# A change to a kernel

A Trainium2 kernel in raw Bass. Each change is traced through the code before it is run; then its result is given, and at the end why.

## The inputs

From the reference program:

~~~python
kernel_name = 'mk_prb_d1_jaxref_r2_07ff84'
_drawn_inputs = setup_inputs
def setup_inputs(seed: int=0):
    np.random.seed(seed)
    _w = jnp.asarray
    def _L0_attn_setup():
        import jax, jax.numpy as jnp
        import numpy as np
        N_HEAD = 16
        Q_DIM = 64
        V_DIM = 64
        WINDOW = 129
        DIL = 1
        key = jax.random.key(seed)
        ks = jax.random.split(key, 9)
        B, N, E = (1, 1024, 512)
        s = 0.02
        return {'x': jax.random.normal(ks[0], (B, N, E), jnp.float32), 'Wq': jax.random.normal(ks[1], (E, N_HEAD * Q_DIM), jnp.float32) * s, 'bq': jax.random.normal(ks[2], (N_HEAD * Q_DIM,), jnp.float32) * s, 'Wk': jax.random.normal(ks[3], (E, N_HEAD * Q_DIM), jnp.float32) * s, 'bk': jax.random.normal(ks[4], (N_HEAD * Q_DIM,), jnp.float32) * s, 'Wv': jax.random.normal(ks[5], (E, N_HEAD * V_DIM), jnp.float32) * s, 'bv': jax.random.normal(ks[6], (N_HEAD * V_DIM,), jnp.float32) * s, 'Wo': jax.random.normal(ks[7], (N_HEAD * V_DIM, E), jnp.float32) * s, 'bo': jax.random.normal(ks[8], (E,), jnp.float32) * s}
    _L0_attn_in = _L0_attn_setup()
    def _L0_ffn_setup():
        import jax, jax.numpy as jnp
        import numpy as np
        D_MODEL = 512
        M = 64
        INNER = 16
        key = jax.random.key(seed)
        ks = jax.random.split(key, 9)
        def init(k, shape, fan_in):
            bound = 1.0 / np.sqrt(fan_in)
            return jax.random.uniform(k, shape, jnp.float32, -bound, bound)
        x = jax.random.normal(ks[0], (16, 2048, D_MODEL), dtype=jnp.float32)
        Win = init(ks[1], (D_MODEL, M), D_MODEL)
        bin_ = init(ks[2], (M,), D_MODEL)
        W1 = init(ks[3], (M, INNER), 1)
        b1 = init(ks[4], (M, INNER), 1)
        W2 = init(ks[5], (M, INNER), INNER)
        b2 = init(ks[6], (M,), INNER)
        Wout = init(ks[7], (M, D_MODEL), M)
        bout = init(ks[8], (D_MODEL,), M)
        return {'x': x, 'Win': Win, 'bin_': bin_, 'W1': W1, 'b1': b1, 'W2': W2, 'b2': b2, 'Wout': Wout, 'bout': bout}
    _L0_ffn_in = _L0_ffn_setup()
    _d = {'L0_attn_x': _L0_attn_in['x'], 'L0_attn_Wq': _L0_attn_in['Wq'], 'L0_attn_bq': _L0_attn_in['bq'], 'L0_attn_Wk': _L0_attn_in['Wk'], 'L0_attn_bk': _L0_attn_in['bk'], 'L0_attn_Wv': _L0_attn_in['Wv'], 'L0_attn_bv': _L0_attn_in['bv'], 'L0_attn_Wo': _L0_attn_in['Wo'], 'L0_attn_bo': _L0_attn_in['bo'], 'L0_ffn_Win': _L0_ffn_in['Win'], 'L0_ffn_bin_': _L0_ffn_in['bin_'], 'L0_ffn_W1': _L0_ffn_in['W1'], 'L0_ffn_b1': _L0_ffn_in['b1'], 'L0_ffn_W2': _L0_ffn_in['W2'], 'L0_ffn_b2': _L0_ffn_in['b2'], 'L0_ffn_Wout': _L0_ffn_in['Wout'], 'L0_ffn_bout': _L0_ffn_in['bout']}
    _x0 = _d['L0_attn_x']
    _d['L0_attn_x'] = jax.random.normal(jax.random.fold_in(jax.random.key(seed), 1), (8, 1024, 512), dtype=_x0.dtype)
    del _x0
    return _d
def setup_inputs(seed=0):
    import zlib
    import numpy as np
    out = dict(_drawn_inputs(seed))
    spreads = {}
    factors = {'L0_attn_bq': 25.596,
     'L0_attn_bk': 41.617,
     'L0_attn_bv': 4.228,
     'L0_attn_bo': 3.025,
     'L0_ffn_bin_': 8.0}
    for name, (base, spread) in spreads.items():
        noise = np.random.default_rng([zlib.crc32(name.encode()), seed]).standard_normal(out[name].shape)
        drawn = base * np.exp(spread * noise) if base else spread * noise
        out[name] = jnp.asarray(drawn.astype(out[name].dtype))
    for name, factor in factors.items():
        out[name] = (out[name] * factor).astype(out[name].dtype)
    return out
~~~

## The kernel

This version passes the check below. Parts that the changes do not touch are left out, as marked.

~~~python
from contextlib import ExitStack
import concourse.bass as bass
from concourse import mybir
F32 = mybir.dt.float32
F32R = mybir.dt.float32r
F16 = mybir.dt.float16
AXIS_X = mybir.AxisListType.X
ALU = mybir.AluOpType
ACT = mybir.ActivationFunctionType
P = 128
def band_attention_ffn(nc, x, Wq, bq, Wk, bk, Wv, bv, Wo, bo, Win, bin_, W1, b1, W2, b2, Wout, bout, out):
    B, N, E = x.shape
    HD = Wq.shape[1]
    D = 64
    PAIRS = HD // P
    M, INNER = W1.shape
    T = N // P
    KC = E // P
    HALF = 64
    WIN = 2 * P
    LINE = N // 2
# ... lines 22 to 26 left out
    with ExitStack() as ctx:
        def sb(name, shape, dt=F32):
            return ctx.enter_context(nc.sbuf_tensor(name, shape, dt))
        def bank(name):
            return ctx.enter_context(nc.psum_tensor(name, [P, 512], F32))
        def sem(name):
            return ctx.enter_context(nc.semaphore(name))
# ... lines 34 to 39 left out
        ffn_g_parts = [sb(f"ffn_g_{part}", [P, LINE], F32R) for part in ("hi", "lo")]
        xT = [sb(f"xT_{part}", [P, KC, N], F16) for part in ("hi", "lo")]
        w_raw = sb("w_raw", [P, 2, 3, KC, P])
        w_split = sb("w_split", [P, 3, 2, KC, P], F16)
        w = [w_split[:, :, part] for part in range(2)]
        wo_raw = sb("wo_raw", [P, 2, E])
        wo_split = sb("wo_split", [P, 2, E], F16)
        wo = [wo_split[:, part] for part in range(2)]
        w_kept = nc.dram_tensor("w_kept", [PAIRS, P, 3, 2, KC, P], F16, kind="Internal").ap()
        wo_kept = nc.dram_tensor("wo_kept", [PAIRS, P, 2, E], F16, kind="Internal").ap()
# ... lines 50 to 56 stand in the diff
        o_sum = [sb(f"o_sum{i}", [P, LINE]) for i in range(2)]
        oT = [sb(f"oT_{part}", [P, N], F16) for part in ("hi", "lo")]
        mask = sb("mask", [P, WIN])
        ident = sb("ident", [P, P])
# ... lines 61 to 64 left out
        bias_scaled = sb("bias_scaled", [P, 3, PAIRS])
        top, top_used, top_inv, top_dif = sb("top", [P, 5]), sb("top_used", [P, 5]), sb("top_inv", [P, 5]), sb("top_dif", [P, 5])
        w_scale, win_scale, win_unit = sb("w_scale", [P, PAIRS + 2, 4]), sb("win_scale", [P, 1]), sb("win_unit", [P, 2])
        unit_s, unit_o = sb("unit_s", [P, PAIRS]), sb("unit_o", [P, PAIRS])
        unit_part = sb("unit_part", [P, 2])
# ... lines 70 to 76 stand in the diff
        ffn_bin = sb("ffn_bin", [P, 1])
        w1c, b1c, w2c = sb("w1c", [P, INNER]), sb("b1c", [P, INNER]), sb("w2c", [P, INNER])
        b2c = sb("b2c", [P, 1])
        stats = sb("stats", [P, T, 6])
        mean_var = sb("mean_var", [P, T, 2])
        minus_half, var_eps = sb("minus_half", [P, T]), sb("var_eps", [P, T])
# ... lines 83 to 93 stand in the diff
        XT_BANK = (6, 7, 4, 5, 0, 1, 4, 5)
        FIRST_XT_BANK = (4, 5, 0, 2)
        FFN_IN_BANK = (6, 7)
        FFN_OUT_BANK = ((6, 3), (0, 1), (6, 7), (6, 3))
        BIAS_BANK = 1
        TOP_BANK, LAST_TOP_BANK, FIRST_TOP_BANK, TOP_COLUMN = 1, 3, (1, 6), 32
        WARM_UP = 28
        bias_rows_in, win_in, const_in = sem("bias_rows_in"), sem("win_in"), sem("const_in")
        bias_T, bias_in = sem("bias_T"), sem("bias_in")
        x_quarter = [sem(f"x_quarter_{i}") for i in range(4)]
        x_in = [sem(f"x_in_{i}") for i in range(2)]
        wo_in = [sem(f"wo_in_{s}") for s in range(2)]
        w_in = [[sem(f"w_in_{s}{p}") for p in range(2)] for s in "vqk"]
        w_got, wo_got = [sem(f"w_got_{s}") for s in "vqk"], sem("wo_got")
        stored = [sem(f"stored_{i}") for i in range(2)]
        pool_set, dve_set, win_ready, wout_ready = sem("pool_set"), sem("dve_set"), sem("win_ready"), sem("wout_ready")
        ident_set, mask_set, bias_sum = sem("ident_set"), sem("mask_set"), sem("bias_sum")
        ln_stats, ln_agg, ln_eps = sem("ln_stats"), sem("ln_agg"), sem("ln_eps")
        ln_rstd, ln_shift = sem("ln_rstd"), sem("ln_shift")
        xn_ready, xn_first = sem("xn_ready"), sem("xn_first")
# ... lines 114 to 122 stand in the diff
        l_scaled = sem("l_scaled")
        w_top = [sem(f"w_top_{s}") for s in ("v", "q", "k", "o", "win")]
        top_sum, top_ready, root_ready, top_split = sem("top_sum"), sem("top_ready"), sem("root_ready"), sem("top_split")
        win_top_sum, win_top_ready, win_root_ready = sem("win_top_sum"), sem("win_top_ready"), sem("win_root_ready")
        win_top_split, w_scaled, win_scaled = sem("win_top_split"), sem("w_scaled"), sem("win_scaled")
        ones_set, bias_squares = sem("ones_set"), sem("bias_squares")
        bias_ready, unit_s_ready, unit_o_ready = sem("bias_ready"), sem("unit_s_ready"), sem("unit_o_ready")
        win_unit_ready = sem("win_unit_ready")
        normed, p_hi, p_lo = sem("normed"), sem("p_hi"), sem("p_lo")
        pT_in = [sem(f"pT_in_{half}") for half in range(2)]
        pv_done, o_summed, oT_hi, oT_lo = (sem(s) for s in ("pv_done", "o_summed", "oT_hi", "oT_lo"))
        out_done, out_added = sem("out_done"), sem("out_added")
        bias_added = sem("bias_added")
        ffn_in, ffn_half, ffn_s_in = sem("ffn_in"), sem("ffn_half"), sem("ffn_s_in")
        ffn_relu, ffn_acc, ffn_g_hi, ffn_g_lo = sem("ffn_relu"), sem("ffn_acc"), sem("ffn_g_hi"), sem("ffn_g_lo")
        ffn_out, ffn_added = sem("ffn_out"), sem("ffn_added")
        hi, lo = 0, 1
        PASSES = [(hi, hi), (hi, lo), (lo, hi)]
        V_, Q_, K_ = 0, 1, 2
# ... lines 142 to 180 left out
        def _(sp):
            def load_raw(i, pair):
                sp.dma_start(w_raw[:, pair % 2, i], w_d[i][pair]).then_inc(w_in[i][pair % 2], 16)
            def keep_weights(n, i, pair):
                sp.wait_ge(w_lo[i], n + 1)
                sp.dma_start(w_kept[pair][:, i], w_split[:, i]).then_inc(w_got[i], 16)
            def load_kept(n, i, pair):
                used, count = ((v_proj, 2 * n + 2), (qk_proj, 4 * n + 3), (qk_proj, 4 * n + 4))[i]
                sp.wait_ge(used, count)
                sp.dma_start(w_split[:, i], w_kept[pair][:, i]).then_inc(w_got[i], 16)
            def load_output_raw(pair):
                if pair > 1:
                    sp.wait_ge(wo_lo, pair - 1)
                sp.dma_start(wo_raw[:, pair % 2], wo_d[pair]).then_inc(wo_in[pair % 2], 16)
            def keep_output(n, pair):
                sp.wait_ge(wo_lo, n)
                sp.dma_start(wo_kept[pair], wo_split[:]).then_inc(wo_got, 16)
            def load_output_kept(n, pair):
                sp.wait_ge(out_done, T * (n - 1))
                sp.wait_ge(wo_got, 16 * (n - 1))
                sp.dma_start(wo_split[:], wo_kept[pair]).then_inc(wo_got, 16)
            def transpose_weights(j, half, h, part):
                u = 2 * half + h
                if 2 * j - 1 + half > 0:
                    sp.wait_ge(pv_done, 2 * j - 1 + half)
                sp.wait_ge((p_hi, p_lo)[part], 4 * j + u + 1)
# ... lines 207 to 212 stand in the diff
                sp.dma_start(out_d[b][:, tiles], acc[:, b % 2, tiles]).then_inc(stored[half], 16)
            def load_x(b, half):
                if b - 1 > 0:
                    sp.wait_ge(stored[half], 16 * (b - 1))
                tiles = slice(4 * half, 4 * half + 4)
                sp.dma_start(acc[:, b % 2, tiles], x_d[b][:, tiles]).then_inc(x_in[half], 16)
            def load_network(u):
                rows = slice(u * M, u * M + M)
                sp.dma_start(ffn_bin[rows], bin_.rearrange("(m o) -> m o", o=1)).then_inc(const_in, 16)
                for dst, src in ((w1c, W1), (b1c, b1), (w2c, W2)):
                    sp.dma_start(dst[rows], src).then_inc(const_in, 16)
                sp.dma_start(b2c[rows], b2.rearrange("(m o) -> m o", o=1)).then_inc(const_in, 16)
                sp.dma_start(wout_raw[rows], Wout).then_inc(const_in, 16)
            for i in range(4):
                sp.dma_start(acc[:, 0, 2 * i:2 * i + 2], x_d[0][:, 2 * i:2 * i + 2]).then_inc(x_quarter[i], 16)
                if i == 1:
                    for m in (Q_, K_, V_):
                        load_raw(m, 0)
            sp.dma_start(win_raw[:], Win.rearrange("(k p) m -> p k m", p=P)).then_inc(win_in, 16)
            load_network(0)
            load_network(1)
            sp.dma_start(bias_row[:], bo.rearrange("(o e) -> o e", o=1).broadcast_to([P, E])).then_inc(const_in, 16)
            sp.dma_start(bias_2[:], bout.rearrange("(o e) -> o e", o=1).broadcast_to([P, E])).then_inc(const_in, 16)
# ... lines 236 to 238 left out
            def step(n, b, k, proj=True, attend=True, out_proj=True, split=False, split_next=False, last=False):
# ... lines 240 to 249 left out
                def first_kept(i):
                    sp.wait_ge(w_got[i], 16 * (n + 1))
# ... lines 252 to 262 left out
                if attend:
                    transpose_weights(j, 0, 0, hi)
                    transpose_weights(j, 0, 0, lo)
                    transpose_weights(j, 0, 1, hi)
                if k == 1 and b > 0 and proj:
                    store(b - 1, 0)
                if proj:
                    next_weights(V_)
                if attend:
                    transpose_weights(j, 1, 0, hi)
                    transpose_weights(j, 0, 1, lo)
                if proj:
                    next_weights(Q_)
                if attend:
                    transpose_weights(j, 1, 1, hi)
                if proj:
                    next_weights(K_)
                if n == PAIRS - 1:
                    first_kept(V_)
                    first_kept(Q_)
# ... lines 283 to 288 stand in the diff
            for t in range(T):
                sp.wait_ge(out_added, (B - 1) * PAIRS * T + (PAIRS - 1) * T + t + 1)
                sp.dma_start(out_d[B - 1][:, t], acc[:, (B - 1) % 2, t]).then_inc(stored[t // 4], 16)
            for half in range(2):
                sp.wait_ge(stored[half], 16 * (B + 3))
            for half in range(2):
                sp.wait_ge(x_in[half], 16 * (B - 1))
        @block.gpsimd
        def _(pool):
            pool.memset(ident[:], 0.0).then_inc(pool_set, 1)
# ... lines 299 to 301 left out
            pool.affine_select(out=ident[:], in_=ident[:], compare_op=ALU.not_equal, fill=1.0, base=0,
# ... lines 303 to 306 left out
            def inverse_root(cols, ready, count, done):
                pool.wait_ge(ready, count)
# ... lines 309 to 322 left out
            pool.tensor_tensor(bias_row[:], bias_row[:], bias_2[:], ALU.add).then_inc(bias_sum, 1)
            pool.wait_ge(bias_sum, 1)
            def step(n, b, k, proj=True, attend=True, out_proj=True, last=False, **_):
                j, o = n - 1, n - 2
                def normalise_weights(half):
                    pool.wait_ge(norm_ready, 2 * j + half + 1)
                    for h in range(2):
                        for t in tiles_of(half):
                            c = column(t // 2, h, t % 2)
                            pool.tensor_scalar(probs[:, h, t], probs[:, h, t], inv_l[:, c:c + 1], neg_e[:, c:c + 1],
                                               ALU.mult, ALU.add).then_inc(normed, 1)
                def output_low(half):
                    cols = slice(half * LINE, half * LINE + LINE)
                    pool.wait_ge(oT_hi, 2 * o + half + 1)
                    pool.wait_ge(o_summed, 2 * o + half + 1)
                    pool.tensor_tensor(oT[lo][:, cols], o_sum[half][:], oT[hi][:, cols], ALU.subtract) \
                        .then_inc(oT_lo, 1)
                def weights_low(half, h):
                    pool.wait_ge(p_hi, 4 * j + 2 * half + h + 1)
                    for t in tiles_of(half):
                        last = pool.tensor_tensor(p_split[lo][:, h, t], probs[:, h, t], p_split[hi][:, h, t],
                                                  ALU.subtract)
                    last.then_inc(p_lo, 1)
# ... lines 346 to 380 left out
        def _(act):
# ... lines 382 to 400 left out
            def split_high(n, i):
# ... lines 402 to 406 left out
                act.activation(w[hi][:, i], w_raw[:, n % 2, i], ACT.Identity, scale=w_scale[:, n, i:i + 1]).then_inc(w_hi[i], 1)
            def split_output_high(pair):
# ... lines 409 to 412 left out
                act.activation(wo[hi][:], wo_raw[:, pair % 2], ACT.Identity, scale=w_scale[:, pair + 2, 3:4]).then_inc(wo_hi, 1)
# ... lines 414 to 428 left out
            act.activation(bias_qkv[:, V_].rearrange("p h o -> p (h o)"), ps[BIAS_BANK][:, 0:PAIRS],
                           ACT.Copy, scale=X_SCALE * V_SCALE).then_inc(bias_in, 1)
            act.activation(bias_qkv[:, Q_:].rearrange("p i h o -> p (i h o)"),
                           ps[BIAS_BANK][:, PAIRS:3 * PAIRS], ACT.Copy, scale=X_SCALE).then_inc(bias_in, 1)
# ... lines 433 to 450 left out
            def step(n, b, k, proj=True, attend=True, out_proj=True, split_next=False, last=False, **_):
# ... lines 452 to 461 left out
                def gather(half):
                    rows, other = (slice(0, M), slice(M, P)) if half == 0 else (slice(M, P), slice(0, M))
# ... lines 464 to 468 left out
                    act.activation(ffn_part[rows], ps[FFN_IN_BANK[half]][other], ACT.Identity, bias=ffn_bin[rows],
                                   scale=win_unit[rows, 1:2]).then_inc(ffn_half, 1)
                def relu(q):
                    if q == 0:
                        act.wait_ge(ffn_s_in, 2 * b + 2)
                    if INNER * b + q - 1 > 0:
                        act.wait_ge(ffn_acc, INNER * b + q - 1)
                    act.activation(ffn_h[q % 2], ffn_s, ACT.Relu, bias=b1c[:, q:q + 1], scale=w1c[:, q:q + 1]) \
                        .then_inc(ffn_relu, 1)
                def network_high():
                    act.wait_ge(ffn_acc, INNER * b + INNER)
# ... lines 480 to 485 stand in the diff
                                       accum_out=v_sums[:, 0:1]).then_inc(v_in, 1)
                    else:
                        act.activation(vT[:, HALF + LINE:N], src[:, 0:LINE - HALF], ACT.Identity, scale=V_SCALE,
                                       accum_out=v_sums[:, 1:2])
                        act.activation(vT[:, 0:HALF], src[:, LINE - HALF:LINE], ACT.Identity, scale=V_SCALE,
                                       accum_out=v_sums[:, 2:3]).then_inc(v_in, 1)
                def qk_high(s):
                    dst, half = (qT[hi][:] if s % 2 == 0 else kT[hi][:, HALF:HALF + N]), s // 2
                    act.wait_ge(qk_proj, 4 * n + s + 1)
                    if s == 0 and attend:
                        act.wait_ge(scored, 4 * j + 4)
                    if n < PAIRS:
                        act.wait_ge(bias_ready, k + 1)
                    act.activation(dst[:, half * LINE:half * LINE + LINE], ps[QK_BANK[s]][:], ACT.Identity,
                                   bias=bias_scaled[:, Q_ + s % 2, k:k + 1]).then_inc(qk_hi, 1)
                def weights_high(half, h):
# ... lines 502 to 505 left out
                    act.activation(p_split[hi][:, h, tiles], probs[:, h, tiles], ACT.Copy).then_inc(p_hi, 1)
                def weighted_sums(half):
                    src, cols = ps[PV_BANK[half]], slice(half * LINE, half * LINE + LINE)
                    act.wait_ge(pv_done, 2 * o + half + 1)
                    act.wait_ge(v_back_ready, o + 1)
                    if T * (o - 1) + 4 * half + 4 > 0:
                        act.wait_ge(out_done, T * (o - 1) + 4 * half + 4)
                    act.activation(oT[hi][:, cols], src[:], ACT.Identity, bias=v_back[:, o % 2:o % 2 + 1],
                                   scale=1.0 / P_SCALE).then_inc(oT_hi, 1)
                    if 2 * o - 1 + half > 0:
# ... lines 516 to 525 stand in the diff
                    if ffn and 1 <= k <= 4:
                        relu(4 * k - 4 + i)
                if attend and n <= PAIRS:
                    output_top(j)
                if split_next and attend:
                    for i in (Q_, K_, V_):
# ... lines 532 to 535 left out
                if out_proj:
                    weighted_sums(0)
                if attend:
# ... lines 539 to 560 left out
                if out_proj:
# ... lines 562 to 564 left out
                if attend:
                    weights_high(0, 1)
                if ln_next and k == 6:
# ... lines 568 to 572 left out
                if ln_next and k == 7:
                    x_high(b + 1, 0)
                if ffn and k == 0:
                    gather(0)
                hidden_high(2)
                if split_next:
# ... lines 579 to 584 stand in the diff
                    qk_high(2)
                if split_next:
                    split_high(n + 1, Q_)
                hidden_high(3)
                if attend:
                    weights_high(1, 1)
                if ln_next and k == 7:
                    x_high(b + 1, 2)
                    x_high(b + 1, 3)
                if ffn and k == 0:
                    gather(1)
                if proj:
# ... lines 597 to 605 stand in the diff
                if ln_next and k == 6:
                    normalise(b + 1, 4)
                    normalise(b + 1, 5)
                if ln_next and k == 7:
                    normalise(b + 1, 6)
                    normalise(b + 1, 7)
                if attend and n <= PAIRS:
# ... lines 613 to 615 left out
        def _(dve):
            for part in (hi, lo):
                dve.memset(f32(kT[part][:, 0:HALF]), 0.0).then_inc(dve_set, 1)
                dve.memset(f32(kT[part][:, HALF + N:]), 0.0).then_inc(dve_set, 1)
            def statistics(b, t):
                if b > 0 and t % 4 == 0:
                    dve.wait_ge(x_in[t // 4], 16 * b)
                elif b == 0 and t % 2 == 0:
                    dve.wait_ge(x_quarter[t // 2], 16)
                dve.bn_stats(stats[:, t], acc[:, b % 2, t]).then_inc(ln_stats, 1)
            def mean_and_variance(tiles, seen, done):
                dve.wait_ge(ln_stats, seen)
                for t in tiles:
                    last = dve.bn_aggr(mean_var[:, t], stats[:, t])
                last.then_inc(ln_agg, 1)
# ... lines 631 to 634 left out
            def shift_rows(cols, done):
                dve.wait_ge(ln_rstd, done)
                dve.scalar_tensor_tensor(shift[:, cols], mean_var[:, cols, 0], -1.0, rstd[:, cols],
                                         ALU.mult, ALU.mult).then_inc(ln_shift, 1)
# ... lines 639 to 642 left out
            def x_low(b, i):
# ... lines 644 to 646 left out
                dve.tensor_tensor(xT[lo][:, c, cols], ps[xT_bank(b, i)][:], xT[hi][:, c, cols], ALU.subtract) \
                    .then_inc(xT_lo, 1)
            def read_tops(cols, bank, done, count, ready):
                dve.wait_ge(done, count)
                dve.tensor_scalar(top_used[:, cols], ps[bank][:, TOP_COLUMN + cols.start:TOP_COLUMN + cols.stop],
                                  W_TOP ** -2, (W_FLOOR / W_TOP) ** 2, ALU.mult, ALU.max).then_inc(ready, 1)
            def power_of_two(cols, scale, split, ready, count):
                dve.scalar_tensor_tensor(top_dif[:, cols], top_inv[:, cols], ONE_BIT, top_inv[:, cols],
                                         ALU.mult, ALU.subtract).then_inc(split, 1)
                dve.wait_ge(split, count)
                dve.scalar_tensor_tensor(scale, top_inv[:, cols], ONE_BIT, top_dif[:, cols],
                                         ALU.mult, ALU.subtract).then_inc(ready, 1)
# ... lines 659 to 666 left out
            def output_unit(pair):
                dve.wait_ge(w_scaled, output_scales_of(pair))
                dve.scalar_tensor_tensor(unit_part[:, 1:2], w_scale[:, pair, V_:V_ + 1], X_SCALE * V_SCALE,
                                         w_scale[:, pair + 2, 3:4], ALU.mult, ALU.mult).then_inc(unit_o_ready, 1)
                dve.wait_ge(unit_o_ready, 2 * pair + 1)
                dve.reciprocal(unit_o[:, pair:pair + 1], unit_part[:, 1:2]).then_inc(unit_o_ready, 1)
            def biases_and_unit(pair):
                dve.wait_ge(w_scaled, scales_of(pair))
                dve.tensor_tensor(bias_scaled[:, :, pair], bias_qkv[:, :, pair, 0], w_scale[:, pair, 0:3], ALU.mult) \
                    .then_inc(bias_ready, 1)
                dve.scalar_tensor_tensor(unit_part[:, 0:1], w_scale[:, pair, Q_:Q_ + 1], X_SCALE ** 2,
                                         w_scale[:, pair, K_:K_ + 1], ALU.mult, ALU.mult).then_inc(unit_s_ready, 1)
# ... lines 679 to 731 left out
            def step(n, b, k, proj=True, attend=True, out_proj=True, split_next=False, last=False, **_):
                j, o = n - 1, n - 2
                def mask_scores(tp):
# ... lines 735 to 751 left out
                    dve.tensor_scalar(neg_max[:, cols], row_max[:, cols], -1.0, None, ALU.mult).then_inc(max_ready, 1)
                def denominators(half):
                    cols = slice(T * half, T * half + T)
                    dve.wait_ge(exp_done, 4 * j + 2 * half + 2)
                    dve.scalar_tensor_tensor(row_l[:, cols], e0[:, cols], float(N - WIN), row_sum[:, cols],
                                             ALU.mult, ALU.add).then_inc(l_ready, 1)
                    dve.wait_ge(l_ready, 2 * j + half + 1)
                    dve.tensor_scalar(row_s[:, cols], row_l[:, cols], 1.0 / P_SCALE, None, ALU.mult).then_inc(l_scaled, 1)
# ... lines 760 to 762 left out
                    dve.scalar_tensor_tensor(neg_e[:, cols], e0[:, cols], -1.0, inv_l[:, cols],
                                             ALU.mult, ALU.mult).then_inc(norm_ready, 1)
                def add_output(t, pair=o):
# ... lines 766 to 772 left out
                    if kp == 6 and bp < B and t in (4, 5, 6):
                        dve.wait_ge(ffn_added, T * bp + 2 * (t - 4) + 2)
                    if kp == 7 and bp < B and t in (3, 7):
                        dve.wait_ge(ffn_added, T * bp + (7 if t == 3 else 8))
                    dve.scalar_tensor_tensor(acc[:, parity, t], ps[OUT_BANK[t]][:],
                                             unit_o[:, pair % PAIRS:pair % PAIRS + 1], acc[:, parity, t],
                                             ALU.mult, ALU.add).then_inc(out_added, 1)
                def network_line(half):
                    rows = slice(half * M, half * M + M)
                    dve.wait_ge(ffn_half, 2 * b + half + 1)
                    dve.scalar_tensor_tensor(ffn_s[rows], ps[FFN_IN_BANK[half]][rows], win_unit[rows, 1:2],
                                             ffn_part[rows], ALU.mult, ALU.add).then_inc(ffn_s_in, 1)
                def hidden(q):
# ... lines 786 to 788 left out
                    if q == 0:
                        dve.tensor_scalar(ffn_g, ffn_h[0], w2c[:, 0:1], b2c[:], ALU.mult, ALU.add).then_inc(ffn_acc, 1)
# ... lines 791 to 794 left out
                def network_low():
                    dve.wait_ge(ffn_g_hi, b + 1)
                    dve.tensor_tensor(ffn_g_parts[lo][:], ffn_g, f32(ffn_g_parts[hi][:]), ALU.subtract) \
                        .then_inc(ffn_g_lo, 1)
                def add_network(p):
                    dve.wait_ge(ffn_out, 4 * b + p + 1)
                    dve.wait_ge(out_added, T * o + (p + 1 if k == 6 else 0))
                    dve.wait_ge(bias_added, T * b + T)
                    for h in range(2):
                        t = p + 4 * h
                        dve.tensor_tensor(acc[:, b % 2, t], ps[FFN_OUT_BANK[p][h]][:], acc[:, b % 2, t], ALU.add) \
                            .then_inc(ffn_added, 1)
                def qk_low(s):
                    half = s // 2
                    part = [(qT[p][:] if s % 2 == 0 else kT[p][:, HALF:HALF + N])[:, half * LINE:half * LINE + LINE]
                            for p in (hi, lo)]
                    dve.wait_ge(qk_hi, 4 * n + s + 1)
                    if n < PAIRS:
# ... lines 813 to 832 stand in the diff
                    if ffn and 1 <= k <= 4:
                        hidden(4 * k - 4 + i)
                def row_statistics(i):
                    if ln_next and k in (3, 4):
                        statistics(b + 1, 4 * k - 12 + i)
                if attend:
# ... lines 839 to 844 left out
                if attend:
# ... lines 846 to 869 left out
                if attend:
# ... lines 871 to 873 left out
                if out_proj:
# ... lines 875 to 879 left out
                if out_proj:
# ... lines 881 to 883 left out
                if out_proj:
                    add_output(3)
                if ln_next and k == 7:
                    x_low(b + 1, 0)
# ... lines 888 to 894 stand in the diff
                    split_low(n + 1, V_)
                if ln_next and k == 7:
                    x_low(b + 1, 1)
# ... lines 898 to 904 left out
                if out_proj:
# ... lines 906 to 909 left out
                if ln_next and k == 7:
# ... lines 911 to 916 left out
                    read_tops(tops_of_step(n), LAST_TOP_BANK, top_sum, scaled_in(n), top_ready)
                if proj:
                    qk_low(3)
# ... lines 920 to 933 stand in the diff
                if n == PAIRS:
                    step_scales(n)
                if n == 0:
                    split_network_out()
                if not proj and not attend:
# ... lines 939 to 942 left out
        def _(pe):
            def transpose_tile(b, i, t):
                c = i % KC
                return pe.transpose(ps[xT_bank(b, i)][:, t % 4 * P:t % 4 * P + P], xn[:, t, c * P:c * P + P], ident[:])
            def transpose_x(b, i):
                wait_for_rows(pe, b, i // KC)
                for t in tiles_of(i // KC):
                    last = transpose_tile(b, i, t)
                last.then_inc(xT_done, 1)
            def sum_tops(cols, bank, pair, done):
                out = ps[bank][:, TOP_COLUMN + cols.start:TOP_COLUMN + cols.stop]
                weights = cols.start < 3
                last = pe.matmul(out, ones[:], top[:, cols], start=True, stop=not weights, skip_group_check=True)
                if weights:
                    biases = slice(cols.start, min(cols.stop, 3))
                    last = pe.matmul(ps[bank][:, TOP_COLUMN + biases.start:TOP_COLUMN + biases.stop], ones[:],
                                     bias_squared[:, biases, pair], start=False, stop=True, skip_group_check=True)
                last.then_inc(done, 1)
# ... lines 961 to 971 left out
            pe.transpose(ps[BIAS_BANK][:, 0:3 * PAIRS], bias_rows[:], ident[0:3 * PAIRS, 0:3 * PAIRS]).then_inc(bias_T, 1)
# ... lines 973 to 977 left out
            for t, ready, count in ((2, xn_first, 1), (0, xn_ready, 1), (3, xn_first, 2), (1, xn_ready, 2)):
                pe.wait_ge(ready, count)
                for i in range(KC):
                    last = transpose_tile(0, i, t)
                    if t == 1:
                        last.then_inc(xT_done, 1)
# ... lines 984 to 986 left out
            def step(n, b, k, proj=True, attend=True, out_proj=True, split=False, last=False, **_):
                j, o = n - 1, n - 2
                ln_next = proj and not last
                def scores(tp):
                    if tp == 0:
                        pe.wait_ge(qk_lo, 4 * j + 4)
                    for i in range(2):
                        t = 2 * tp + i
                        for a, (qp, kp) in enumerate(PASSES):
                            for h in range(2):
                                rows = slice(h * D, h * D + D)
                                last = pe.matmul(ps[SCORE_BANK[tp][h]][:, i * WIN:i * WIN + WIN],
                                                 qT[qp][rows, t * P:t * P + P], kT[kp][rows, t * P:t * P + WIN],
                                                 start=(a == 0), stop=(a == 2))
                    last.then_inc(scored, 1)
                def project(i, half, done, dst):
# ... lines 1003 to 1006 left out
                    for c in range(KC):
                        if n == 0 and i == Q_ and half == 0:
                            pe.wait_ge(xT_lo, c + 1)
                        for a, (wp, xp) in enumerate(PASSES):
                            last = pe.matmul(dst[:], w[wp][:, i, c], xT[xp][:, c, half * LINE:half * LINE + LINE],
                                             start=(c == 0 and a == 0), stop=(c == KC - 1 and a == 2))
                    last.then_inc(done, 1)
                def project_qk(s):
                    project(Q_ + s % 2, s // 2, qk_proj, ps[QK_BANK[s]])
                def project_out(t):
# ... lines 1017 to 1022 left out
                    for a, (op, wp) in enumerate(PASSES):
                        last = pe.matmul(ps[OUT_BANK[t]][:], oT[op][:, t * P:t * P + P], wo[wp][:], start=(a == 0),
                                         stop=(a == 2))
                    last.then_inc(out_done, 1)
                def network_in(half):
                    if half == 0 and b == 0:
                        pe.wait_ge(win_ready, 1)
                    for c in range(KC):
                        for xp in (hi, lo):
                            last = pe.matmul(ps[FFN_IN_BANK[half]][:], win[:, c].rearrange("p u m -> p (u m)"),
                                             xT[xp][:, c, half * LINE:half * LINE + LINE],
                                             start=(c == 0 and xp == hi), stop=(c == KC - 1 and xp == lo))
                    last.then_inc(ffn_in, 1)
                def network_out(p):
                    if p == 0:
                        pe.wait_ge(ffn_g_lo, b + 1)
                        pe.wait_ge(wout_ready, 1)
                    for a, (gp, wp) in enumerate(PASSES):
                        for h in range(2):
                            rows = slice(h * M, h * M + M)
# ... lines 1043 to 1053 stand in the diff
                        first, end = max(2 * c - 1, 0), min(2 * c + 1, 8)
                        q0 = max(c - 1, 0) * P
# ... lines 1056 to 1062 stand in the diff
                    last.then_inc(pv_done, 1)
                def masks_read(tp):
                    pe.wait_ge(masked, 16 * j + 4 * tp + 4)
                def outputs_added(t):
                    pe.wait_ge(out_added, T * o + t + 1)
                def earlier_outputs_added(t):
                    if o > 0:
                        pe.wait_ge(out_added, T * (o - 1) + t + 1)
                def qk_split(s):
                    pe.wait_ge(qk_lo, 4 * n + s + 1)
                if attend:
                    earlier_outputs_added(5)
# ... lines 1075 to 1088 stand in the diff
                    earlier_outputs_added(7)
                    scores(2)
                    scores(3)
                if out_proj:
                    if attend:
                        masks_read(1)
                    else:
                        pe.wait_ge(o_summed, 2 * o)
                    weigh_values(1)
                if proj:
                    if attend:
                        masks_read(1)
                    project_qk(1)
                if proj and k == 0:
                    if attend:
# ... lines 1104 to 1106 left out
                if proj:
                    if n == 0:
                        pe.wait_ge(win_top_ready, 1)
                    if out_proj:
                        pe.wait_ge(o_summed, 2 * o + 1)
                    project(V_, 0, v_proj, ps[V_BANK[0]])
                if n < PAIRS:
                    if attend:
                        masks_read(2)
                    elif n == 0:
                        pe.wait_ge(xT_lo, 6)
                    sum_step_tops(n, TOP_BANK)
                if proj and k == 0:
                    if attend:
                        masks_read(3)
                    transpose_x(b, 6)
                    transpose_x(b, 7)
# ... lines 1124 to 1133 stand in the diff
                    elif attend:
                        masks_read(2)
                    project_out(1)
                if proj and k == 7:
                    pe.wait_ge(v_in, 2 * n + 1)
                    pe.wait_ge(o_summed, 2 * o + 2)
                    network_out(3)
                if out_proj and k == 0:
                    if proj:
                        pe.wait_ge(xT_lo, T * b + 7)
# ... lines 1144 to 1146 left out
                if proj:
                    if k == 0:
                        pe.wait_ge(xT_lo, T * b + T)
                    elif attend:
# ... lines 1151 to 1154 left out
                if proj and k == 6:
                    pe.wait_ge(v_in, 2 * n + 1)
                    pe.wait_ge(o_summed, 2 * o + 2)
                    network_out(0)
                if proj and ln_next and k == 7:
                    pe.wait_ge(ffn_added, T * b + T)
# ... lines 1161 to 1167 left out
                if proj and k == 0:
                    pe.wait_ge(v_in, 2 * n + 1)
                    network_in(0)
                if proj and k == 6:
                    outputs_added(1)
                    pe.wait_ge(v_in, 2 * n + 2)
# ... lines 1174 to 1180 left out
                if out_proj:
                    if proj:
                        pe.wait_ge(v_in, 2 * n + 2)
                        if k == 6:
                            pe.wait_ge(ffn_added, T * b + 4)
# ... lines 1186 to 1188 left out
                if proj and k == 6:
                    outputs_added(0)
                    pe.wait_ge(ffn_added, T * b + 2)
# ... lines 1192 to 1197 left out
                if proj and k == 0:
                    if out_proj:
                        outputs_added(0)
                    else:
                        qk_split(0)
                    network_in(1)
                if n == PAIRS:
                    pe.wait_ge(o_summed, 2 * o + 2)
                    sum_step_tops(n, LAST_TOP_BANK)
                if proj:
                    if out_proj:
                        pe.wait_ge(o_summed, 2 * o + 2)
                    if n == PAIRS:
                        pe.wait_ge(top_ready, scaled_in(n))
                    if k == 6:
                        pe.wait_ge(ffn_added, T * b + 2)
# ... lines 1214 to 1237 stand in the diff
                        pe.wait_ge(xT_lo, T * (b + 1) + 3)
                    project_out(6)
                    outputs_added(3)
                    if proj and ln_next and k == 7:
                        pe.wait_ge(xT_lo, T * (b + 1) + 4)
# ... lines 1243 to 1261 left out
~~~

## The check

Each version is built for the chip and then run in the instruction-level simulator with its race detector on. The run must end, and the outputs must be finite and agree with the reference within bounds. A version can fail by a data race, a semaphore race, a deadlock, NaN or inf, wrong values, a read of memory that it has not written, or a refusal by the build. The simulator fills memory that was never written with NaN and refuses most reads of bytes that still belong to an earlier tile.

## Change 1, to the kernel above

~~~diff
--- before.py
+++ after.py
@@ -50,7 +50,8 @@
         qT = [sb(f"qT_{part}", [P, N], F32R) for part in ("hi", "lo")]
         kT = [sb(f"kT_{part}", [P, N + 2 * HALF], F32R) for part in ("hi", "lo")]
         vT = sb("vT", [P, N])
-        v = sb("v", [P, 2, T, 2, 2, D], F16)
+        v_split = [sb(f"v_{part}", [P, N], F16) for part in ("hi", "lo")]
+        v = sb("v", [P, 2, 2, T, 2, D], F16)
         probs = sb("probs", [P, 2, T, WIN])
         p_split = [sb(f"p_{part}", [P, 2, T, WIN], F16) for part in ("hi", "lo")]
         pT = [[[sb(f"pT{half}{h}_{part}", [P, 2 * T // 2, P], F16) for part in ("hi", "lo")] for h in range(2)] for half in range(2)]
@@ -70,7 +71,7 @@
         bias_squared = sb("bias_squared", [P, 3, PAIRS])
         ones = sb("ones", [P, P])
         squares = sb("squares", [P, E], F16)
-        win_raw = sb("win_raw", [P, KC, M])
+        win_raw = p_split[1][:, 0, 0:2].rearrange("p t w -> p (t w)").bitcast(F32).rearrange("p (k m) -> p k m", m=M)
         win = sb("win", [P, KC, 2, M], F16)
         wout_raw = o_sum[0]
         wout = [sb(f"wout_{part}", [P, E], F32R) for part in ("hi", "lo")]
@@ -83,11 +84,11 @@
         rstd, shift = sb("rstd", [P, T]), sb("shift", [P, T])
         row_max, neg_max, row_sum, e0 = (sb(s, [P, 2 * T]) for s in ("row_max", "neg_max", "row_sum", "e0"))
         row_l, row_s, inv_l, neg_e = (sb(s, [P, 2 * T]) for s in ("row_l", "row_s", "inv_l", "neg_e"))
-        v_sums, v_mean, v_new = sb("v_sums", [P, 3]), sb("v_mean", [P, 2]), sb("v_new", [P, 1])
+        v_sums, v_mean, v_neg = sb("v_sums", [P, 3]), sb("v_mean", [P, 2]), sb("v_neg", [P, 1])
         v_back = sb("v_back", [P, 2])
         ps = [bank(f"ps{i}") for i in range(8)]
         SCORE_BANK = ((0, 1), (2, 3), (0, 1), (4, 5))
-        V_BANK, VT_BANK = (6, 1), (6, 7)
+        V_BANK = (6, 1)
         QK_BANK = (7, 2, 2, 3)
         OUT_BANK = (7, 0, 4, 5, 1, 0, 4, 5)
         PV_BANK = (6, 3)
@@ -114,9 +115,9 @@
         xT_done, xT_hi, xT_lo = sem("xT_done"), sem("xT_hi"), sem("xT_lo")
         w_hi, w_lo = ([sem(f"w_{part}_{s}") for s in "vqk"] for part in ("hi", "lo"))
         wo_hi, wo_lo = sem("wo_hi"), sem("wo_lo")
-        v_proj, v_in, v_stat, v_centered = sem("v_proj"), sem("v_in"), sem("v_stat"), sem("v_centered")
+        v_proj, v_in, v_stat = sem("v_proj"), sem("v_in"), sem("v_stat")
         v_back_ready = sem("v_back_ready")
-        v_T, v_hi, v_lo = sem("v_T"), sem("v_hi"), sem("v_lo")
+        v_hi, v_lo, v_got = sem("v_hi"), sem("v_lo"), sem("v_got")
         qk_proj, qk_hi, qk_lo = sem("qk_proj"), sem("qk_hi"), sem("qk_lo")
         scored, masked, max_ready = sem("scored"), sem("masked"), sem("max_ready")
         exp_done, l_ready, inv_ready, norm_ready = sem("exp_done"), sem("l_ready"), sem("inv_ready"), sem("norm_ready")
@@ -207,6 +208,13 @@
                 sp.dma_start_transpose(pT[half][h][part][:],
                                        p_split[part][:, h, 4 * half:4 * half + 4].rearrange("p t w -> p (t w)")) \
                     .then_inc(pT_in[half], 16)
+            def transpose_values(n):
+                if n >= 2:
+                    sp.wait_ge(pv_done, 2 * n - 2)
+                for part, ready in ((hi, v_hi), (lo, v_lo)):
+                    sp.wait_ge(ready, n + 1)
+                    sp.dma_start_transpose(v[:, n % 2, part].rearrange("p t h d -> p t (h d)"), v_split[part][:]) \
+                        .then_inc(v_got, 16)
             def store(b, half):
                 tiles = slice(4 * half, 4 * half + 4)
                 sp.wait_ge(out_added, b * PAIRS * T + (PAIRS - 1) * T + 4 * half + 4)
@@ -283,6 +291,8 @@
                 if attend:
                     transpose_weights(j, 1, 0, lo)
                     transpose_weights(j, 1, 1, lo)
+                if proj:
+                    transpose_values(n)
                 if n == PAIRS - 1:
                     first_kept(K_)
             run_steps(sp, step)
@@ -480,6 +490,8 @@
                     act.activation(ffn_g_parts[hi][:], ffn_g, ACT.Copy).then_inc(ffn_g_hi, 1)
                 def value_lines(half):
                     act.wait_ge(v_proj, 2 * n + half + 1)
+                    if half == 0 and n > 0:
+                        act.wait_ge(v_lo, n)
                     src = ps[V_BANK[half]]
                     if half == 0:
                         act.activation(vT[:, HALF:HALF + LINE], src[:], ACT.Identity, scale=V_SCALE,
@@ -516,10 +528,11 @@
                         act.wait_ge(oT_lo, 2 * o - 1 + half)
                     act.activation(o_sum[half][:], src[:], ACT.Identity, bias=v_back[:, o % 2:o % 2 + 1],
                                    scale=1.0 / P_SCALE).then_inc(o_summed, 1)
-                def values_high(i):
-                    act.wait_ge(v_T, 2 * n + i + 1)
-                    act.activation(v[:, n % 2, 4 * i:4 * i + 4, :, hi, :].rearrange("p c h d -> p (c h) d"),
-                                   ps[VT_BANK[i]][:].rearrange("p (c d) -> p c d", d=D), ACT.Copy).then_inc(v_hi, 1)
+                def values_high():
+                    act.wait_ge(v_stat, 3 * n + 3)
+                    if n > 0:
+                        act.wait_ge(v_got, 32 * n)
+                    act.activation(v_split[hi][:], vT[:], ACT.Identity, bias=v_neg[:]).then_inc(v_hi, 1)
                 ffn = proj
                 ln_next = proj and not last
                 def hidden_high(i):
@@ -579,6 +592,8 @@
                     split_high(n + 1, V_)
                 if ln_next and k == 7:
                     x_high(b + 1, 1)
+                if proj:
+                    values_high()
                 if attend:
                     weights_high(1, 0)
                 if proj:
@@ -597,9 +612,6 @@
                     qk_high(3)
                 if split_next:
                     split_high(n + 1, K_)
-                if proj:
-                    values_high(0)
-                    values_high(1)
                 if ln_next and k == 5:
                     normalise(b + 1, 0)
                     normalise(b + 1, 1)
@@ -813,20 +825,26 @@
                         dve.wait_ge(bias_ready, k + 1)
                     dve.scalar_tensor_tensor(part[lo], ps[QK_BANK[s]][:], bias_scaled[:, Q_ + s % 2, k:k + 1],
                                              f32(part[hi]), ALU.add, ALU.subtract).then_inc(qk_lo, 1)
-                def centre_values():
+                def value_means():
                     dve.wait_ge(v_in, 2 * n + 2)
                     dve.tensor_tensor(v_mean[:, 0:1], v_sums[:, 0:1], v_sums[:, 1:2], ALU.add).then_inc(v_stat, 1)
                     dve.wait_ge(v_stat, 3 * n + 1)
                     dve.tensor_tensor(v_mean[:, 1:2], v_mean[:, 0:1], v_sums[:, 2:3], ALU.add).then_inc(v_stat, 1)
                     dve.wait_ge(v_stat, 3 * n + 2)
-                    dve.tensor_scalar(v_new[:], v_mean[:, 1:2], 1.0 / N, None, ALU.mult).then_inc(v_stat, 1)
+                    if n > 0:
+                        dve.wait_ge(v_hi, n)
+                    dve.tensor_scalar(v_neg[:], v_mean[:, 1:2], -1.0 / N, None, ALU.mult).then_inc(v_stat, 1)
                     dve.wait_ge(v_stat, 3 * n + 3)
-                    dve.tensor_scalar(vT[:], vT[:], v_new[:], None, ALU.subtract).then_inc(v_centered, 1)
-                def values_low(i):
-                    part = [v[:, n % 2, 4 * i:4 * i + 4, :, p, :].rearrange("p c h d -> p (c h) d") for p in (hi, lo)]
-                    dve.wait_ge(v_hi, 2 * n + i + 1)
-                    dve.tensor_tensor(part[lo], ps[VT_BANK[i]][:].rearrange("p (c d) -> p c d", d=D), part[hi],
-                                      ALU.subtract).then_inc(v_lo, 1)
+                    if out_proj:
+                        dve.wait_ge(o_summed, 2 * o + 2)
+                    if n < PAIRS:
+                        dve.wait_ge(bias_ready, k + 1)
+                    dve.tensor_tensor(v_back[:, n % 2:n % 2 + 1], bias_scaled[:, V_, k:k + 1], v_neg[:], ALU.subtract) \
+                        .then_inc(v_back_ready, 1)
+                def values_low():
+                    dve.wait_ge(v_hi, n + 1)
+                    dve.scalar_tensor_tensor(v_split[lo][:], vT[:], v_neg[:], v_split[hi][:],
+                                             ALU.add, ALU.subtract).then_inc(v_lo, 1)
                 ffn = proj
                 ln_next = proj and not last
                 def hidden_unit(i):
@@ -888,7 +906,7 @@
                 if ffn and k == 6:
                     add_network(1)
                 if proj:
-                    centre_values()
+                    value_means()
                 if ffn and k == 0:
                     network_line(0)
                 if split_next:
@@ -920,14 +938,7 @@
                 if split_next:
                     split_low(n + 1, K_)
                 if proj:
-                    values_low(0)
-                    values_low(1)
-                    if out_proj:
-                        dve.wait_ge(o_summed, 2 * o + 2)
-                    if n < PAIRS:
-                        dve.wait_ge(bias_ready, k + 1)
-                    dve.tensor_tensor(v_back[:, n % 2:n % 2 + 1], v_new[:], bias_scaled[:, V_, k:k + 1], ALU.add) \
-                        .then_inc(v_back_ready, 1)
+                    values_low()
                 hidden_unit(3)
                 if ln_next and k == 5:
                     shift_rows(slice(0, T), b + 3)
@@ -1043,11 +1054,6 @@
                             last = pe.matmul(ps[FFN_OUT_BANK[p][h]][:], ffn_g_parts[gp][rows, p * P:p * P + P],
                                              wout[wp][rows], start=(a == 0), stop=(a == 2))
                     last.then_inc(ffn_out, 1)
-                def transpose_values(i):
-                    for c in range(4):
-                        last = pe.transpose(ps[VT_BANK[i]][:, c * P:c * P + P],
-                                            vT[:, (4 * i + c) * P:(4 * i + c + 1) * P], ident[:])
-                    last.then_inc(v_T, 1)
                 def weigh_values(half):
                     pe.wait_ge(pT_in[half], 64 * (o + 1))
                     for c in range(5):
@@ -1056,7 +1062,7 @@
                         for a, (vp, pp) in enumerate(PASSES):
                             for h in range(2):
                                 last = pe.matmul(ps[PV_BANK[half]][h * D:h * D + D, q0:q0 + (end - first) * P],
-                                                 v[:, o % 2, (4 * half + c) % T, h, vp],
+                                                 v[:, o % 2, vp, (4 * half + c) % T, h],
                                                  pT[half][h][pp][:, first:end].rearrange("p c q -> p (c q)"),
                                                  start=(c == 0 and a == 0), stop=(c == 4 and a == 2),
                                                  skip_group_check=True)
@@ -1075,14 +1081,17 @@
                     scores(0)
                     scores(1)
                 if out_proj:
-                    if n <= B * PAIRS:
-                        pe.wait_ge(v_lo, 2 * n - 1)
+                    if k == 0 and proj:
+                        pe.wait_ge(xT_lo, T * b + 4)
+                    if k == 1 and proj:
+                        pe.wait_ge(ffn_s_in, 2 * b + 2)
+                    if k == 7:
+                        pe.wait_ge(ffn_added, T * b + 6)
+                    pe.wait_ge(v_got, 32 * (o + 1))
                     weigh_values(0)
                 if proj:
-                    if n > 0:
-                        pe.wait_ge(v_lo, 2 * n)
-                        if k == 0:
-                            pe.wait_ge(xT_lo, T * b + 4)
+                    if n == 1:
+                        pe.wait_ge(ffn_s_in, 2 * b + 2)
                     project_qk(0)
                 if attend:
                     masks_read(0)
@@ -1124,10 +1133,8 @@
                 if out_proj:
                     if proj:
                         qk_split(0)
-                    elif attend:
-                        pe.wait_ge(v_lo, 2 * n)
                     else:
-                        pe.wait_ge(out_added, T * o)
+                        pe.wait_ge(out_added, T * o - T + 1)
                     project_out(0)
                     if proj and k == 0:
                         pe.wait_ge(xT_lo, T * b + 5)
@@ -1214,24 +1221,6 @@
                     if k == 7:
                         pe.wait_ge(ffn_added, T * b + T)
                     project_qk(3)
-                if proj:
-                    pe.wait_ge(v_centered, n + 1)
-                    if k == 0:
-                        pe.wait_ge(ffn_s_in, 2 * b + 1)
-                    elif k == 6:
-                        pe.wait_ge(ffn_added, T * b + 6)
-                    elif k == 7 and ln_next:
-                        pe.wait_ge(xT_lo, T * (b + 1) + 1)
-                    transpose_values(0)
-                    if k == 0:
-                        pe.wait_ge(ffn_s_in, 2 * b + 2)
-                    elif k == 7 and ln_next:
-                        pe.wait_ge(xT_lo, T * (b + 1) + 2)
-                    elif out_proj:
-                        outputs_added(0)
-                    else:
-                        qk_split(0)
-                    transpose_values(1)
                 if out_proj:
                     outputs_added(2)
                     if proj and ln_next and k == 7:
~~~

### Trace

1. The diff, hunk by hunk.
 - `v_split` is added: two [128,1024] F16. `v` becomes [P, 2, 2, T, 2, D], with the part before the tile.
 - `win_raw` becomes a bitcast view of `p_split[1]`.
 - `v_new` becomes `v_neg`, and `VT_BANK` (6,7) goes.
 - Semaphores `v_centered` and `v_T` go, and `v_got` arrives.
 - SP: `transpose_values(n)` adds two DMA transposes at the step's end.
 - ACT: `value_lines(0)` gains a `v_lo` wait. `values_high` becomes one op and moves ahead of `weights_high(1, 0)`.
 - DVE: `value_means` also writes `v_back`. `values_low` is one op.
 - PE: the value transposes go. Waits change ahead of `weigh_values(0)`, `project_qk(0)` and `project_out(0)`, and the operand index of `v` changes.

2. Shapes. `v_split[part][:]` is [128,1024] F16. The destination `v[:, n % 2, part]`, seen as "p t (h d)", is [128,8,128]. The existing `pT` transposes have exactly this form, 1024 columns to [P, 8, P]. The result is v[key, t, hd] = vT[hd, t*128+key]. The matmul reads `v[:, o % 2, vp, (4 * half + c) % T, h]`, which is [128,64] at the right place. The Trainium skill's DMA page asks for a 2-byte dtype, an SBUF destination, HWDGE and a partition count in multiples of 16, and all hold. Every transpose printed is issued from SP, so there is one stream.

3. `win_raw` view: `[:, 0, 0:2]` is 512 F16 = 1024 B = 256 F32 = KC*M = 4*64. Could Pool's `weights_low(0, 0)` overwrite it too early? The first such write is in step 1, behind `p_hi`, which needs `normed`, which needs `norm_ready` from DVE in step 1. ACT, DVE and Pool are by then past their step 0 work. `win` is needed by `network_in(0)` in step 0 through `win_ready`. The exact readers are in left-out lines, but each compute engine that could read it lies on that chain.

4. Space: +4096 B for `v_split`, -1024 B for `win_raw`, so +3072 B. Several allocations are left out, so the total cannot be formed.

5. Arithmetic. `v_neg` = -sum/N. The high part is fp16(vT+v_neg), and the low part is (vT+v_neg)-hi. `v_back` = bias - v_neg = bias + mean, as before. The operands are SBUF on ACT and DVE, both legal.

6. Does the shared `v_got` let a wait be met by the wrong DMA? Step n issues two DMAs of +16. PE waits `32 * (o + 1)` = 32(n-1) while step n-1's transposes may be in flight. Those wait `v_hi >= n`, and `values_high` of step n-1 waits `v_got >= 32*(n-1)` first. So nothing from step n-1 can increment before 32(n-1) is reached. For n=2: step 1's DMAs start only after 32, and PE waits 32. At n=65 PE waits 2048, the full total. No mixture is possible.

7. Overwrites of `v_split`. High: `values_high` waits 32n, both earlier DMAs done. Low: `values_low` waits `v_hi >= n+1`, which carries the same fact. Overwrite of `v[:, n%2]`: SP waits `pv_done >= 2n-2`, and pair n-2 ends at 2(n-2)+2 = 2n-2. Exact.

8. `vT`, `v_sums` and `v_neg`. `value_lines(0)` in step n waits `v_lo >= n`, after DVE's last read of `vT`; `v_lo` also implies `v_hi` n. `v_sums` was read earlier on DVE. ACT reading its own `vT` writes goes through `v_in 2n+2`, then `v_stat 3n+3`. `v_neg` is rewritten after `v_hi >= n`, and DVE reads it after `v_stat 3n+3`.

9. `v_back[:, n%2]` is now written earlier. Its last readers are `weighted_sums` of pair n-2. The line `dve.wait_ge(o_summed, 2 * o + 2)` moved along with the write, as did `bias_ready`.

10. Bank 6, previous user before each `weigh_values(0)` up to n=64:
 - k=0, b>0: x transposes 0..3 of step k=7; wait `xT_lo T*b+4`.
 - k=1: `network_in(0)`; wait `ffn_s_in 2b+2`.
 - k=7: `network_out(2)` in step 6; wait `ffn_added T*b+6`.
 - k=2..6: V projection half 0. Its reader gives `v_in`, and with out_proj PE waits `v_in 2n+2` within the step.
 - n=2 follows a step without out_proj. `scores(0)` waits `qk_lo >= 8`, and DVE's `qk_low(3)` of step 1 comes after `value_means`, which waited `v_in 4`. Ordered.
 - n=64: `project_qk(3)` in step 63 waited `ffn_added T*b+T`, which covers `network_out(3)`.

11. Bank 7 before `project_qk(0)`. With out_proj, the previous step's `outputs_added(2)` gives T*o+3, which covers tile 0. At k=0, 1 and 7 the waits of step 10 sit earlier on the same queue. n=1 has no `weigh_values`, and `if n == 1: pe.wait_ge(ffn_s_in, 2 * b + 2)` supplies it. At n=2 `qk_lo >= 8` covers the read of QK 0.

12. Bank 7 before `project_out(0)` without proj. At n=64, o=62, the wait is 8*62-8+1 = 489, which is tile 0 of pair 61, its last user beyond the already split QK result. At n=65 it is 497, tile 0 of pair 62. Right.

13. Waits removed with the PE block, for other banks. `scores(0)` in step 7 writes banks 0 and 1; `network_out(1)` was released by `ffn_added T*b+4` in step 6. Bank 3 was released by `ffn_added T*b+2`. Banks 4 and 5 at k=7 keep `xT_lo` +3 and +4. Bank 1 after step 0 (V half 1): `qk_lo 4` follows `value_means` on DVE, hence `v_in 2`.

14. Deadlock? ACT now stops at `values_high` until DVE's `value_means`. That needs `v_in 2n+2`, and `value_lines(1)` cannot stand after `qk_high(2)` in the printed remainder, so it is earlier. It needs `o_summed 2o+2`, whose `weighted_sums(1)` is not among the later ACT lines either. DVE ahead of `value_means` finishes `add_output(3)`, `add_network(1)` and `x_low(b+1, 0)`, whose `x_high(b+1, 0)` precedes `values_high`. Nothing printed there needs `weights_high(1, 0)` or `qk_high(2)`.

15. SP now stops at each step's end until `v_lo n+1`. In step 0 nothing held it there before. A load issued only in SP's step 1 but needed in step 0 would hang. The printed `next_weights` calls all precede `transpose_values`, and `values_low` needs only step n work. The body of `next_weights` is left out. ACT's wait for 32n needs SP's step n-1 only, so no cycle is seen.

16. Weighing up: every new buffer has both its read and its overwrite guarded, and each bank freed by the removed transposes has a replacement wait. The riskiest new access is `weigh_values(0)` writing bank 6 across step boundaries, closed by the `xT_lo`, `ffn_s_in` and `ffn_added` waits at k=0, 1 and 7. Remaining doubt lies in left-out lines: space and SP ordering. The forecast is a pass.

Verdict before the run: it passes the check (chance of passing: 83 in 100).

### Result

The version failed with a data race.

~~~text
PsumBankConflict: PSUM bank conflict (core 0): PE WRITE(ps0) and the earlier DVE READ(ps0) both use PSUM bank 0, partitions 0-31, and nothing orders them: the earlier instruction is DVE instruction #4441 and engine PE is only synchronized with DVE instructions through #4439.
Prior Instruction I-17166 : DVE TensorScalarPtr wait:S[out_done]>=502 out=[dt.float32@acc_set+6656:[[8192, 128], [1, 512]]] in=[dt.float32@ps0_set:[[512, 128], [1, 512]], dt.float32@unit_o_set+6:[[8, 128], [1, 1]], dt.float32@acc_set+6656:[[8192, 128], [1, 512]]] op0=AluOpType.mult reverse0=False op1=AluOpType.add reverse1=False apply_transpose=False is_tensor_scalar_addr=False is_scalar_tensor_tensor=True is_tensor_tensor_scan=False negate_second_output=False  update:S[out_added]++1
Current Instruction I-33023 :  PE Matmult out=[dt.float32@ps0_set:[[512, 128], [1, 512]]] in=[dt.float16@wo_split_set:[[1024, 128], [1, 512]], dt.float16@oT_hi_set+128:[[1024, 128], [1, 128]]] start_tensor_calc=True stop_tensor_calc=False tile_size=(128, 128) tile_position=(0, 0) 
~~~

## Trying a fix

DVE's earlier read waits `out_done` >= 502 = 8*62+6. Its acc offset 6656 = 13*512 is parity 1, tile 5, so it is `add_output(5)` of pair 62 on `OUT_BANK[5]` = 0. PE's later write has `oT_hi` column 128: `project_out(1)` of pair 63, also bank 0, in step 65. There neither `proj` nor `attend` holds, so no wait stands between `project_out(0)` and `project_out(1)`. The change lowered the wait ahead of both from `T * o` = 504 to `T * o - T + 1` = 497, enough for tile 0 only. Tile 5 needs 502; tiles 6 and 7 of pair 62, on banks 4 and 5, likely leaned on the same wait. A repair must cover the whole previous pair: `T * o`, which guards all these banks at once.

~~~diff
--- before.py
+++ after.py
@@ -1135,5 +1135,5 @@
                         qk_split(0)
                     else:
-                        pe.wait_ge(out_added, T * o - T + 1)
+                        pe.wait_ge(out_added, T * o)
                     project_out(0)
                     if proj and k == 0:
~~~

At step 65 the count 504 covers every output tile of pair 62, so banks 7, 0, 4, 5 and 1 are free of its reads, and the earlier version waited for this same count there. At step 64 the count is 496, which `earlier_outputs_added(7)` ahead of `scores(2)` already demands, so no new deadlock is expected. The values and a race hidden behind this late one are the remaining risk, and a small one. Chance of passing: 90 in 100.

The patched version passed the check.

The run confirms that waiting for 504 removes the reported conflict; the patched version was not run on a chip. It cures the fault. It gives up the earlier release of `project_out(0)` in step 65. A wait for 502 ahead of `project_out(1)` would also order bank 0, with tiles 6 and 7 then to be checked separately, so the try's "A repair must cover the whole previous pair" is too strict. What the try says of those tiles is a guess at left-out lines, as is "no wait": `project_out` opens with such lines.

## Why change 1 failed

A wait also orders every later write on its queue, so its count must suit the last reader of each bank that no other wait covers before the write. In step 65 `earlier_outputs_added(5)` does not run, and before the change `T * o` stood in for it. A chip could fail here too. The Trainium skill's PSUM page says a TensorE write and a VectorE read on one bank and quadrant at once raise `PSUM_COLLISION` and mostly return wrong data.

The trace in hindsight. Step 12 went wrong. It checked `T * o - T + 1` for bank 7 and `project_out(0)` only, and ended "Right". Its 489 and 497 are correct for that call, but the wait also stood guard for the next one.

The assumption was that a wait protects only the line after it. The lowered wait did not even add order: `outputs_added(3)` at the tail of step 64 had already asked for 500, which is still short of tile 5.

Step 13 looked at bank 0 only for `scores(0)`, which does not run in step 65, and step 16's "each bank freed by the removed transposes has a replacement wait" asked about freed banks, not about the weakened wait. Step 10 is loose too: by `XT_BANK`, of x transposes 0 to 3 only transpose 0 uses bank 6.

To carry over. When a change lowers a wait's count, list every later access that relied on the old count, on that queue or on an engine that waits for one of that queue's later increments, until another wait supplies the same order. For each, compare the last conflicting use by another engine with what the new count and the other waits before the access cover. A later wait on the same semaphore ends the list only if its count is high enough. Do this separately for the drain steps, where conditional waits such as `if attend` are skipped.
